# A change to a kernel

A Trainium2 kernel in raw Bass. Each change is traced through the code before it is run; then its result is given, and at the end why.

## The inputs

From the reference program:

~~~python
kernel_name = 'mk_gnn_resnorm_d1_gnn_r8_c26de4'
_drawn_inputs = setup_inputs
def setup_inputs(seed: int=0):
    np.random.seed(seed)
    _w = jnp.asarray
    def _rec_inputs():
        import jax
        import jax.numpy as jnp
        _gk = jax.random.key(seed)
        x = -0.000202 + 1 * jax.random.normal(jax.random.fold_in(_gk, 1), (6250, 128), jnp.float32)
        _s = jax.random.randint(jax.random.fold_in(_gk, 2), (100000,), 0, 6250, jnp.int32)
        _d = jax.random.randint(jax.random.fold_in(_gk, 3), (100000,), 0, 6250, jnp.int32)
        _loop = jnp.arange(6250, dtype=jnp.int32)
        src = jnp.concatenate([_s, _d, _loop])
        dst = jnp.concatenate([_d, _s, _loop])
        _o = jnp.argsort(dst, stable=True)
        src = src[_o]
        dst = dst[_o]
        edge_attr_64 = -7.08334e-05 + 0.999895 * jax.random.normal(jax.random.fold_in(_gk, 11), (206250, 64), jnp.float32)
        return (x, src, dst, edge_attr_64)
    x, src, dst, edge_attr_64 = _rec_inputs()
    def _L0_gnn_setup():
        import jax, jax.numpy as jnp
        import numpy as np
        N_NODES = 6250
        N_EDGES = 75000
        HIDDEN = 128
        N_RBF = 64
        key = jax.random.key(seed)
        ks = jax.random.split(key, 12)
        s = 1.0 / np.sqrt(HIDDEN)
        sr = 1.0 / np.sqrt(N_RBF)
        return {'h': jax.random.normal(ks[0], (N_NODES, HIDDEN), dtype=jnp.float32), 'rbf': jax.random.normal(ks[1], (N_EDGES, N_RBF), dtype=jnp.float32), 'edge_index': jax.random.randint(ks[2], (2, N_EDGES), 0, N_NODES, dtype=jnp.int64), 'We1': jax.random.uniform(ks[3], (N_RBF, HIDDEN), jnp.float32, -sr, sr), 'be1': jax.random.uniform(ks[4], (HIDDEN,), jnp.float32, -sr, sr), 'We2': jax.random.uniform(ks[5], (HIDDEN, HIDDEN), jnp.float32, -s, s), 'be2': jax.random.uniform(ks[6], (HIDDEN,), jnp.float32, -s, s), 'Wlin': jax.random.uniform(ks[7], (HIDDEN, HIDDEN), jnp.float32, -s, s), 'Wn1': jax.random.uniform(ks[8], (HIDDEN, HIDDEN), jnp.float32, -s, s), 'bn1': jax.random.uniform(ks[9], (HIDDEN,), jnp.float32, -s, s), 'Wn2': jax.random.uniform(ks[10], (HIDDEN, HIDDEN), jnp.float32, -s, s), 'bn2': jax.random.uniform(ks[11], (HIDDEN,), jnp.float32, -s, s)}
    _L0_gnn_all = _L0_gnn_setup()
    _L0_gnn_in = {k: v for k, v in _L0_gnn_all.items() if k in ('We1', 'be1', 'We2', 'be2', 'Wlin', 'Wn1', 'bn1', 'Wn2', 'bn2')}
    del _L0_gnn_all
    return {'x': x, 'src': src, 'dst': dst, 'edge_attr_64': edge_attr_64, 'L0_gnn_We1': _L0_gnn_in['We1'], 'L0_gnn_be1': _L0_gnn_in['be1'], 'L0_gnn_We2': _L0_gnn_in['We2'], 'L0_gnn_be2': _L0_gnn_in['be2'], 'L0_gnn_Wlin': _L0_gnn_in['Wlin'], 'L0_gnn_Wn1': _L0_gnn_in['Wn1'], 'L0_gnn_bn1': _L0_gnn_in['bn1'], 'L0_gnn_Wn2': _L0_gnn_in['Wn2'], 'L0_gnn_bn2': _L0_gnn_in['bn2']}
def setup_inputs(seed=0):
    import zlib
    import numpy as np
    out = dict(_drawn_inputs(seed))
    spreads = {}
    factors = {'L0_gnn_be1': 8.0, 'L0_gnn_be2': 3.746, 'L0_gnn_bn1': 6.283}
    for name, (base, spread) in spreads.items():
        noise = np.random.default_rng([zlib.crc32(name.encode()), seed]).standard_normal(out[name].shape)
        drawn = base * np.exp(spread * noise) if base else spread * noise
        out[name] = jnp.asarray(drawn.astype(out[name].dtype))
    for name, factor in factors.items():
        out[name] = (out[name] * factor).astype(out[name].dtype)
    return out
~~~

## The kernel

This version passes the check below. Lines that stand in the diff are not repeated here, as marked.

~~~python
from contextlib import ExitStack
import concourse.bass as bass
from concourse import mybir
P = 128
TILES = 4
# ... lines 6 to 13 stand in the diff
ACT = mybir.ActivationFunctionType
F32 = mybir.dt.float32
BF16 = mybir.dt.bfloat16
I32 = mybir.dt.int32
AX = mybir.AxisListType
def build_gnn_layer(nc, xT, x_rows, rbfT, srcT, dstT, first_dst,
                    We1, be1, We2, be2, Wlin, Wn1, bn1, Wn2, bn2, out):
    H = P
    NBLK = x_rows.shape[1] // H
    NPAD = P * NBLK
    NSUP = first_dst.shape[1]
    NCHUNK = rbfT.shape[0]
    K = rbfT.shape[1] // 2
    LOOPS = NSUP // BODY
# ... lines 28 to 36 stand in the diff
    with ctx:
        def sb(name, shape, dt):
            return ctx.enter_context(nc.sbuf_tensor(name, shape, dt))
        def sem(name):
            return ctx.enter_context(nc.semaphore(name))
        xT_h2T = sb("xT_h2T", [P, NPAD], F32)
        hl_y = sb("hl_y", [P, NBLK * H], F32)
        x_sb = sb("x_sb", [P, NBLK * H], F32)
        aggT = sb("aggT", [P, AGG_COLS], F32)
        rbf_sb = sb("rbf_sb", [P, 2, 2 * SUP], F32)
        idx_sb = sb("idx_sb", [P, 2, CHUNK * TILES], I32)
        hl_src = sb("hl_src", [P, BODY, TILES * H], F32)
        h1_sb = sb("h1_sb", [P, 2, SUP], F32)
        msg_sb = sb("msg_sb", [P, 2, TILES * H], F32)
        onehot = sb("onehot", [P, 2, TILES * WIN], F32)
        dst_i = sb("dst_i", [P, NSUP * TILES], I32)
# ... lines 53 to 60 stand in the diff
        Wlin_sb = sb("Wlin_sb", [P, H], F32)
        Wn1_sb = sb("Wn1_sb", [P, H], F32)
        Wn2_sb = sb("Wn2_sb", [P, H], F32)
        be1_sb = sb("be1_sb", [P, 1], F32)
        bn1_sb = sb("bn1_sb", [P, 1], F32)
        bias3 = sb("bias3", [3, 2, H], F32)
        part3 = sb("part3", [3, 3, 2, H], BF16)
        rest3 = sb("rest3", [3, 2, 2, H], F32)
        diff3 = sb("diff3", [3, 3], I32)
        eye3 = sb("eye3", [3, 3], F32)
        mix3 = sb("mix3", [3, 2, 2, H], F32)
        split_rows = sb("split_rows", [3, 2, ROWS * H], BF16)
        ones3 = sb("ones3", [3, P], BF16)
        ones_col = sb("ones_col", [P, 1], F32)
        iota_i = sb("iota_i", [P, WIN], I32)
        stats = sb("stats", [P, NBLK, 6], F32)
        mean_var = sb("mean_var", [P, NBLK, 2], F32)
        std = sb("std", [P, NBLK], F32)
        rstd = sb("rstd", [P, NBLK], F32)
        shift = sb("shift", [P, NBLK], F32)
        def bank(name):
# ... lines 82 to 90 stand in the diff
        weights_loaded = sem("weights_loaded")
        biases_loaded = sem("biases_loaded")
        dst_loaded = sem("dst_loaded")
        x_loaded = sem("x_loaded")
        consts_made = sem("consts_made")
        chain = sem("chain")
        hl_ready = sem("hl_ready")
        hl_out_act = sem("hl_out_act")
        hl_out_dve = sem("hl_out_dve")
        table_stored = sem("table_stored")
        split_ready = sem("split_ready")
        iota_ready = sem("iota_ready")
        missed_counted = sem("missed_counted")
        missed_summed = sem("missed_summed")
        flag_ready = sem("flag_ready")
        rbf_loaded = [sem("rbf_loaded0"), sem("rbf_loaded1")]
        idx_loaded = [sem("idx_loaded0"), sem("idx_loaded1")]
        gathered = [sem(f"gathered{i}") for i in range(BODY)]
        h1_ready = sem("h1_ready")
        silu_done = sem("silu_done")
        w_ready = sem("w_ready")
        onehot_ready = sem("onehot_ready")
        msg_ready = sem("msg_ready")
        agg_ready = sem("agg_ready")
        added = sem("added")
        p2_rbf = sem("p2_rbf")
        p2_idx = sem("p2_idx")
        p2_gathered = sem("p2_gathered")
        p2_h1 = sem("p2_h1")
        p2_silu = sem("p2_silu")
        p2_w = sem("p2_w")
        p2_msg = sem("p2_msg")
        p2_onehot = sem("p2_onehot")
        p2_agg = sem("p2_agg")
        p2_added = sem("p2_added")
        p2_moved = sem("p2_moved")
        p2_set = sem("p2_set")
        pass2_done = sem("pass2_done")
        o1_ready = sem("o1_ready")
        h2_ready = sem("h2_ready")
        o2_ready = sem("o2_ready")
        y_ready = sem("y_ready")
        stats_ready = sem("stats_ready")
        mv_ready = sem("mv_ready")
        var_ready = sem("var_ready")
        std_ready = sem("std_ready")
        ln_ready = sem("ln_ready")
        normed_dve = sem("normed_dve")
        normed_act = sem("normed_act")
        out_stored = sem("out_stored")
        def nth(it, j):
            return it * BODY + j
        def turn(it, j, period):
            return it * (BODY // period) + j // period + 1
        def rbf_of(j):
            slot, half, pair = (j // CHUNK) % 2, j % 2, (j % CHUNK) // 2
# ... lines 147 to 158 stand in the diff
            with eng.Fori(0, NSUP // CHUNK) as c:
                for j in range(CHUNK):
                    step(c, j)
# ... lines 162 to 171 stand in the diff
            per = -(-NBLK // XLOADS)
            for i in range(XLOADS):
                a, b = i * per * P, min(NBLK, (i + 1) * per) * P
                sp.dma_start(xT_h2T[:, a:b], xT[:, a:b]).then_inc(xT_loaded[i], 16)
            def load_chunk(c, slot):
# ... lines 177 to 187 stand in the diff
                    sp.wait_ge(gathered[half * CHUNK + j], it * (16 * TILES))
                sp.wait_ge(h1_ready, c * CHUNK - CHUNK)
                load_chunk(c, half)
            with sp.Fori(1, LOOPS) as it:
                next_chunk(it, 0)
# ... lines 193 to 215 stand in the diff
            pool.iota(diff3[:, :], [[1, 3]], base=0, channel_multiplier=-1).then_inc(consts_made, 1)
            pool.wait_ge(table_stored, 16 * NGRP)
            rows_used = pool.alloc_register("rows_used")
            pool.reg_mov(rows_used, 0)
            loads2 = pool.alloc_register("loads2")
            pool.reg_mov(loads2, 0)
            def gather(slot_tile, out_slot, t, done):
                pool.indirect_dma_start(
                    hl_src[:, out_slot, t * H:(t + 1) * H], None, hl_table[:, :],
                    bass.IndirectOffsetOnAxis(ap=slot_tile, axis=0)).then_inc(done, 16)
            def step(it, j):
                slot = (j // CHUNK) % 2
                if j % CHUNK == 0:
                    pool.wait_ge(idx_loaded[slot], turn(it, j, BODY) * 16)
                if not at_first(it, j, BODY):
                    pool.reg_add(rows_used, rows_used, 1)
                    pool.wait_ge(table_stored, 16 * NGRP)
                    pool.wait_ge(msg_ready, rows_used)
                for t in range(TILES):
                    col = (j % CHUNK) * TILES + t
                    gather(idx_sb[:, slot, col:col + 1], j, t, gathered[j])
            run(pool, step)
            def second():
                def step2(c, j):
                    pool.reg_add(loads2, loads2, 16)
                    pool.wait_ge(table_stored, 16 * NGRP)
                    pool.wait_ge(p2_idx, loads2)
                    for t in range(TILES):
                        gather(idx_sb[:, 0, t:t + 1], 0, t, p2_gathered)
                run_second(pool, step2)
            if_missed(pool, second)
        @block.scalar
        def _(act):
            act.dma_start(Wlin_sb[:, :], Wlin).then_inc(wlin_loaded, 16)
            act.dma_start(dst_i[:, :], dstT).then_inc(dst_loaded, 16)
            act.dma_start(first_bc[:, :], first_dst.partition_broadcast(P)).then_inc(dst_loaded, 16)
            for k, b in enumerate((be2, bn2)):
                act.dma_start(bias3[:, k, :], b.rearrange("(a h) -> a h", a=1).partition_broadcast(3))\
                   .then_inc(biases_loaded, 16)
            for half in range(2):
                act.dma_start(We1_sb[half * K:(half + 1) * K, :], We1).then_inc(weights_loaded, 16)
            for w_sb, w in ((We2_sb, We2), (Wn1_sb, Wn1), (Wn2_sb, Wn2)):
                act.dma_start(w_sb[:, :], w).then_inc(weights_loaded, 16)
            for b_sb, b in ((be1_sb, be1), (bn1_sb, bn1)):
                act.dma_start(b_sb[:, :], b.rearrange("(h a) -> h a", a=1)).then_inc(weights_loaded, 16)
            for g in range(0, NGRP, 2):
                b0, b1 = GROUPS[g]
                act.wait_ge(hl_ready, g + 1)
                act.activation(hl_y[:, b0 * H:b1 * H], four_banks[g % 4][:, 0:(b1 - b0) * H],
                               ACT.Copy).then_inc(hl_out_act, 1)
            act.wait_ge(weights_loaded, 16 * 7)
            def step(it, j):
                act.wait_ge(h1_ready, nth(it, j) + 1)
                if not at_first(it, j, 2):
# ... lines 270 to 276 stand in the diff
                    act.activation(h1_sb[:, 0, :], h1_ps[0][:, :], ACT.Silu,
# ... lines 278 to 297 stand in the diff
            pe.wait_ge(wlin_loaded, 16)
            for g, (b0, b1) in enumerate(GROUPS):
                if g >= 4:
                    pe.wait_ge(hl_out_act if g % 2 == 0 else hl_out_dve, g // 2 - 1)
                for b in range(b0, b1):
                    if b % per == 0:
                        pe.wait_ge(xT_loaded[b // per], 16)
                    last = pe.matmul(four_banks[g % 4][:, (b - b0) * H:(b - b0 + 1) * H],
# ... lines 306 to 312 stand in the diff
            pe.wait_ge(hl_out_act, (NGRP + 1) // 2)
            pe.wait_ge(hl_out_dve, NGRP // 2)
            def with_bias(ps, k, lhsTs, rhs, done):
                n = len(lhsTs)
                pe.matmul(ps[:, 0:n * H], ones3[:, :], split_rows[:, k, 0:n * H], start=True, stop=False)
                for t, lhsT in enumerate(lhsTs):
                    last = pe.matmul(ps[:, t * H:(t + 1) * H], lhsT, rhs, start=False, stop=(t == n - 1))
                last.then_inc(done, 1)
            def first_product(it, j):
                half = j % 2
                if (j % CHUNK) == 0:
                    pe.wait_ge(rbf_loaded[(j // CHUNK) % 2], turn(it, j, BODY) * 16)
                if not at_first(it, j, 2):
                    pe.wait_ge(silu_done, nth(it, j) - 1)
                pe.matmul(h1_ps[half][:, :], We1_sb[half * K:(half + 1) * K, :], rbf_of(j),
                          start=True, stop=True).then_inc(h1_ready, 1)
            def second_product(it, j):
                pe.wait_ge(silu_done, nth(it, j) + 1)
                if not at_first(it, j, 2):
                    pe.wait_ge(msg_ready, nth(it, j) - 1)
                with_bias(w_ps[j % 2], 0, [h1_sb[:, j % 2, t * P:(t + 1) * P] for t in range(TILES)],
# ... lines 334 to 340 stand in the diff
                pe.wait_ge(onehot_ready, nth(it, j) + 1)
                pe.wait_ge(msg_ready, nth(it, j) + 1)
                if not at_first(it, j, 2):
                    pe.wait_ge(added, nth(it, j) - 1)
                segment_sum(agg_ps[j % 2], j % 2, agg_ready)
            first_product(0, 0)
            first_product(0, 1)
            second_product(0, 0)
            def step(it, j):
                to_come = TAIL - j if isinstance(it, int) and it == LOOPS else BODY
                if to_come > 2:
                    first_product(it, j + 2)
# ... lines 353 to 359 stand in the diff
                    pe.wait_ge(p2_rbf, (n + 1) * 16)
                    pe.matmul(h1_ps[0][:, :], We1_sb[half * K:(half + 1) * K, :],
                              rbf_sb[half * K:(half + 1) * K, 0, 0:SUP], start=True, stop=True).then_inc(p2_h1, 1)
# ... lines 363 to 385 stand in the diff
            def link(ins):
                links[0] += 1
                ins.then_inc(chain, 1)
                dve.wait_ge(chain, links[0])
            dve.memset(ones_col[:, :], 1.0)
# ... lines 391 to 397 stand in the diff
            link(dve.tensor_tensor(rest3[:, 0, :, :], bias3[:, :, :], part3[:, 0, :, :], ALU.subtract))
            link(dve.tensor_copy(part3[:, 1, :, :], rest3[:, 0, :, :]))
            link(dve.tensor_tensor(rest3[:, 1, :, :], rest3[:, 0, :, :], part3[:, 1, :, :], ALU.subtract))
            link(dve.tensor_copy(part3[:, 2, :, :], rest3[:, 1, :, :]))
            link(dve.tensor_scalar(mix3[:, 0, :, :], part3[:, 0, :, :], eye3[:, 0:1], None, ALU.mult))
            link(dve.scalar_tensor_tensor(out=mix3[:, 1, :, :], in0=part3[:, 1, :, :], scalar=eye3[:, 1:2],
                                          in1=mix3[:, 0, :, :], op0=ALU.mult, op1=ALU.add))
            for k in range(2):
                rows = split_rows[:, k, :].rearrange("p (t h) -> p t h", t=ROWS)
                dve.scalar_tensor_tensor(
                    out=rows, in0=part3[:, 2, k, :].unsqueeze(1).to_broadcast([3, ROWS, H]), scalar=eye3[:, 2:3],
                    in1=mix3[:, 1, k, :].unsqueeze(1).to_broadcast([3, ROWS, H]),
                    op0=ALU.mult, op1=ALU.add).then_inc(split_ready, 1)
            dve.wait_ge(dst_loaded, 32)
            link(dve.tensor_tensor(rel[:, :].rearrange("p (s t) -> p s t", t=TILES),
                                   dst_i[:, :].rearrange("p (s t) -> p s t", t=TILES),
                                   first_bc[:, :].unsqueeze(2).to_broadcast([P, NSUP, TILES]), ALU.subtract))
# ... lines 415 to 429 stand in the diff
            def step(it, j):
                n, place = nth(it, j), j % 2
                if not at_first(it, j, 2):
                    dve.wait_ge(agg_ready, n - 1)
                make_onehot(place, rel[:, bass.ds(n * TILES, TILES)], onehot_ready)
                dve.wait_ge(w_ready, n + 1)
                dve.wait_ge(gathered[j], turn(it, j, BODY) * 16 * TILES)
                dve.tensor_tensor(msg_sb[:, place, :], w_ps[place][:, :], hl_src[:, j, :],
                                  ALU.mult).then_inc(msg_ready, 1)
                if not at_first(it, j, 1):
                    add_window(n - 1, 1 - place)
# ... lines 441 to 456 stand in the diff
                    dve.wait_ge(p2_gathered, (n + 1) * (16 * TILES))
                    dve.tensor_tensor(msg_sb[:, 0, :], w_ps[0][:, :], hl_src[:, 0, :], ALU.mult).then_inc(p2_msg, 1)
                    dve.tensor_copy(left[:, :], rel[:, bass.ds(n * TILES, TILES)]).then_inc(p2_set, 1)
# ... lines 460 to 504 stand in the diff
    import concourse.bacc as bacc
    from concourse.bass_utils import run_bass_kernel_spmd
    x, src, dst, rbf = (np.asarray(inputs[k]) for k in ("x", "src", "dst", "edge_attr_64"))
    nodes, hidden = x.shape
    edges, k = rbf.shape
    nblk = -(-nodes // P)
    nsup = -(-edges // SUP)
    nchunk = -(-nsup // CHUNK)
    more = nchunk * CHUNK * SUP - edges
    x_pad = np.concatenate([x, np.zeros((nblk * P - nodes, hidden), x.dtype)])
    assert nblk * P > nodes or edges == nsup * SUP
    src_pad = np.concatenate([src, np.full(more, min(nodes, nblk * P - 1), src.dtype)])
    dst_pad = np.concatenate([dst, np.full(more, dst[-1], dst.dtype)])[:nsup * SUP]
# ... lines 518 to 524 stand in the diff
        "dstT": dst_pad.reshape(nsup * TILES, P).T,
        "first_dst": dst_pad[::SUP].reshape(1, nsup),
    }
    for name in WEIGHTS:
        arrays[name] = np.asarray(inputs["L0_gnn_" + name])
    arrays = {f"in_{n}": np.ascontiguousarray(a) for n, a in arrays.items()}
# ... lines 531 to 537 stand in the diff
~~~

## The check

Each version is built for the chip and then run in the instruction-level simulator with its race detector on. The run must end, and the outputs must be finite and agree with the reference within bounds. A version can fail by a data race, a semaphore race, a deadlock, NaN or inf, wrong values, a read of memory that it has not written, or a refusal by the build. The simulator fills memory that was never written with NaN and refuses most reads of bytes that still belong to an earlier tile. The race detector takes semaphore waits and drains, with what follows from them, as order. Queue order serves between TensorE's matmuls and transposes, except in the row-tile case below; on another engine it does not order a compute instruction's write after an earlier compute instruction's read, whatever the distance. It also counts as data races, when nothing orders them, two engines on one PSUM bank and 32-partition quadrant, reads included; two matmuls from different row tiles of one tiling mode into one bank and quadrant; and two Pool instructions in which different Q7 cores both read or both write the same 16 partitions, the cores being counted from each operand's start partition. A wait on an engine's compute instruction covers its earlier compute instructions. Most reads of SBUF or PSUM bytes last written under another tensor's name are refused, padding included.

## Change 1, to the kernel above

~~~diff
--- before.py
+++ after.py
@@ -6,8 +6,9 @@
 SUP = TILES * P
 CHUNK = 4
 BODY = 8
-WIN = 128
+WIN = 64
 ROWS = 4
+SPLIT_AT = 3
 XLOADS = 4
 LN_EPS = 1e-05
 ALU = mybir.AluOpType
@@ -28,9 +29,17 @@
     TAIL = NSUP - LOOPS * BODY
     NGRP = -(-NBLK // ROWS)
     GROUPS = [(g * ROWS, min(NBLK, (g + 1) * ROWS)) for g in range(NGRP)]
-    AGG_COLS = max(NPAD, NPAD - 1 + WIN)
+    AGG_COLS = NPAD - 1 + WIN
     FAR = float(1 << 20)
     NWIN = -(-NPAD // WIN)
+    PARTS, done_groups = [], 0
+    for it in (LOOPS // 2 + 1, LOOPS - 1):
+        passed = (it * BODY + SPLIT_AT) * NPAD // NSUP - WIN
+        groups = max(done_groups, passed // (ROWS * P))
+        PARTS.append((it, done_groups, groups))
+        done_groups = groups
+    LAST_PART = (done_groups, NGRP)
+    assert 1 < PARTS[0][0] < PARTS[1][0] and all(g1 > g0 for _, g0, g1 in PARTS) and done_groups < NGRP
     assert K * 2 == P and LOOPS >= 2 and TAIL < CHUNK and BODY == 2 * CHUNK
     hl_table = nc.dram_tensor("hl_table", (NPAD, H), F32, kind="Internal").ap()
     ctx = ExitStack()
@@ -53,8 +62,10 @@
         first_bc = sb("first_bc", [P, NSUP], I32)
         rel = sb("rel", [P, NSUP * TILES], F32)
         missed = sb("missed", [P, NSUP * TILES], F32)
-        n_missed = sb("n_missed", [P, 1], F32)
+        below = sb("below", [P, NSUP * TILES], F32)
+        counts = sb("counts", [P, 2 + len(PARTS)], F32)
         any_missed = sb("any_missed", [1, 1], I32)
+        none_late = sb("none_late", [1, 1], I32)
         left = sb("left", [P, TILES], F32)
         We1_sb = sb("We1_sb", [P, H], F32)
         We2_sb = sb("We2_sb", [P, H], F32)
@@ -82,9 +93,12 @@
             return ctx.enter_context(nc.psum_tensor(name, [P, 512], F32))
         h1_ps = [bank("h1_ps0"), bank("h1_ps1")]
         w_ps = [bank("w_ps0"), bank("w_ps1")]
-        agg_ps = [bank("agg_ps0"), bank("agg_ps1")]
-        iota_ps = bank("iota_ps")
-        count_ps = bank("count_ps")
+        agg_bank = bank("agg_bank")
+        agg_ps = [agg_bank[:, 0:WIN], agg_bank[:, WIN:2 * WIN]]
+        node_ps = [bank("node_ps0"), bank("node_ps1")]
+        const_ps = bank("const_ps")
+        iota_ps = const_ps[:, 0:WIN]
+        count_ps = const_ps[:, WIN:WIN + 2]
         four_banks = h1_ps + w_ps
         xT_loaded = [sem(f"xT_loaded{i}") for i in range(XLOADS)]
         wlin_loaded = sem("wlin_loaded")
@@ -147,12 +161,21 @@
             return rbf_sb[half * K:(half + 1) * K, slot, pair * SUP:(pair + 1) * SUP]
         def at_first(it, j, n):
             return isinstance(it, int) and it == 0 and j < n
-        def run(eng, step):
-            for j in range(BODY):
-                step(0, j)
-            with eng.Fori(1, LOOPS) as it:
+        def run(eng, step, nodes=None, after=SPLIT_AT):
+            splits = [it for it, _, _ in PARTS] if nodes else []
+            for n, it in enumerate([0] + splits):
                 for j in range(BODY):
                     step(it, j)
+                    if n and j == after:
+                        nodes(n - 1)
+                end = (splits + [LOOPS])[n]
+                if end - it == 2:
+                    for j in range(BODY):
+                        step(it + 1, j)
+                elif end - it > 2:
+                    with eng.Fori(it + 1, end) as i:
+                        for j in range(BODY):
+                            step(i, j)
             for j in range(TAIL):
                 step(LOOPS, j)
         def run_second(eng, step):
@@ -162,10 +185,25 @@
             for j in range(NSUP % CHUNK):
                 step(NSUP // CHUNK, j)
         def if_missed(eng, body):
-            eng.wait_ge(flag_ready, 1)
+            eng.wait_ge(flag_ready, 2)
             flag = eng.value_load(any_missed[0:1, 0:1], min_val=0, max_val=1)
             with eng.If(flag > 0):
                 body()
+        def if_late(eng, late, body):
+            eng.wait_ge(flag_ready, 2)
+            flag = eng.value_load(none_late[0:1, 0:1], min_val=0, max_val=1)
+            with eng.If(flag < 1 if late else flag > 0):
+                body()
+        def nodes_of(eng, part):
+            def early(n):
+                if_late(eng, False, lambda: part(n, PARTS[n][1], PARTS[n][2], PARTS[n][0] * BODY + SPLIT_AT))
+            def rest():
+                def both():
+                    for n, (_, g0, g1) in enumerate(PARTS):
+                        part(n, g0, g1, None)
+                if_late(eng, True, both)
+                part(len(PARTS), *LAST_PART, None)
+            return early, rest
         block = ctx.enter_context(nc.Block())
         @block.sync
         def _(sp):
@@ -177,11 +215,12 @@
                 sp.dma_start(idx_sb[:, slot, :], srcT[c, :, :]).then_inc(idx_loaded[slot], 16)
                 sp.dma_start(rbf_sb[:, slot, :], rbfT[c, :, :]).then_inc(rbf_loaded[slot], 16)
             load_chunk(0, 0)
-            load_chunk(1, 1)
             table = hl_table.rearrange("(p b) h -> p (b h)", p=P)
             for g, (b0, b1) in enumerate(GROUPS):
                 sp.wait_ge(hl_out_act if g % 2 == 0 else hl_out_dve, g // 2 + 1)
                 sp.dma_start(table[:, b0 * H:b1 * H], hl_y[:, b0 * H:b1 * H]).then_inc(table_stored, 16)
+            load_chunk(1, 1)
+            sp.dma_start(x_sb[:, :], x_rows).then_inc(x_loaded, 16)
             def next_chunk(it, half):
                 c = it * 2 + half
                 for j in range(CHUNK):
@@ -193,23 +232,17 @@
                 next_chunk(it, 1)
             if TAIL:
                 next_chunk(LOOPS, 0)
-            sp.dma_start(x_sb[:, :], x_rows).then_inc(x_loaded, 16)
             def second():
                 sp.wait_ge(added, NSUP)
                 def step(c, j):
                     half, pair = j % 2, j // 2
-                    sp.wait_ge(p2_msg, c * CHUNK + j)
+                    sp.wait_ge(p2_msg, c * CHUNK + j + 1)
                     sp.dma_start(idx_sb[:, 0, 0:TILES],
                                  srcT[c, :, j * TILES:(j + 1) * TILES]).then_inc(p2_idx, 16)
                     sp.dma_start(rbf_sb[half * K:(half + 1) * K, 0, 0:SUP],
                                  rbfT[c, half * K:(half + 1) * K, pair * SUP:(pair + 1) * SUP]).then_inc(p2_rbf, 16)
                 run_second(sp, step)
             if_missed(sp, second)
-            out_v = out.rearrange("(p b) h -> p (b h)", p=P)
-            for g, (b0, b1) in enumerate(GROUPS):
-                sp.wait_ge(normed_dve if g % 2 == 0 else normed_act, g // 2 + 1)
-                sp.dma_start(out_v[:, b0 * H:b1 * H], hl_y[:, b0 * H:b1 * H]).then_inc(out_stored, 16)
-            sp.wait_ge(out_stored, 16 * NGRP)
         @block.gpsimd
         def _(pool):
             pool.iota(iota_i[:, :], [[1, WIN]], base=0, channel_multiplier=0).then_inc(consts_made, 1)
@@ -270,7 +303,26 @@
                     act.wait_ge(w_ready, nth(it, j) - 1)
                 act.activation(h1_sb[:, j % 2, :], h1_ps[j % 2][:, :], ACT.Silu,
                                bias=be1_sb[:, 0:1]).then_inc(silu_done, 1)
-            run(act, step)
+            def part(n, g0, g1, _):
+                for g in range(g0, g1):
+                    b0, b1 = GROUPS[g]
+                    act.wait_ge(o1_ready, g + 1)
+                    act.activation(xT_h2T[:, b0 * P:b1 * P], node_ps[g % 2][:, 0:(b1 - b0) * P], ACT.Silu,
+                                   bias=bn1_sb[:, 0:1]).then_inc(h2_ready, 1)
+                b0, b1 = GROUPS[g0][0], GROUPS[g1 - 1][1]
+                act.wait_ge(var_ready, n + 1)
+                act.activation(std[:, b0:b1], std[:, b0:b1], ACT.Sqrt).then_inc(std_ready, 1)
+                act.wait_ge(ln_ready, 2 * (n + 1))
+                for b in range((b0 + b1) // 2, b1):
+                    row = hl_y[:, b * H:(b + 1) * H]
+                    last = act.activation(row, row, ACT.Identity, bias=shift[:, b:b + 1],
+                                          scale=rstd[:, b:b + 1])
+                last.then_inc(normed_act, 1)
+                for done, c0, c1 in ((normed_dve, b0, (b0 + b1) // 2), (normed_act, (b0 + b1) // 2, b1)):
+                    act.wait_ge(done, n + 1)
+                    act.dma_start(out[:, c0 * H:c1 * H], hl_y[:, c0 * H:c1 * H]).then_inc(out_stored, 16)
+            early, rest = nodes_of(act, part)
+            run(act, step, early, SPLIT_AT + 2)
             def second():
                 def step2(c, j):
                     act.wait_ge(p2_h1, c * CHUNK + j + 1)
@@ -278,20 +330,8 @@
                                    bias=be1_sb[:, 0:1]).then_inc(p2_silu, 1)
                 run_second(act, step2)
             if_missed(act, second)
-            for g, (b0, b1) in enumerate(GROUPS):
-                act.wait_ge(o1_ready, g + 1)
-                act.activation(xT_h2T[:, b0 * P:b1 * P], four_banks[g % 4][:, 0:(b1 - b0) * P], ACT.Silu,
-                               bias=bn1_sb[:, 0:1]).then_inc(h2_ready, 1)
-            act.wait_ge(var_ready, 1)
-            act.activation(std[:, :], std[:, :], ACT.Sqrt).then_inc(std_ready, 1)
-            act.wait_ge(ln_ready, 2)
-            for g in range(1, NGRP, 2):
-                b0, b1 = GROUPS[g]
-                for b in range(b0, b1):
-                    row = hl_y[:, b * H:(b + 1) * H]
-                    last = act.activation(row, row, ACT.Identity, bias=shift[:, b:b + 1],
-                                          scale=rstd[:, b:b + 1])
-                last.then_inc(normed_act, 1)
+            rest()
+            act.wait_ge(out_stored, 16 * 2 * (len(PARTS) + 1))
         @block.tensor
         def _(pe):
             per = -(-NBLK // XLOADS)
@@ -306,7 +346,7 @@
                                      xT_h2T[:, b * P:(b + 1) * P], Wlin_sb[:, :], start=True, stop=True)
                 last.then_inc(hl_ready, 1)
             pe.wait_ge(missed_counted, 1)
-            pe.matmul(count_ps[0:1, 0:1], n_missed[:, :], ones_col[:, :], start=True, stop=True)\
+            pe.matmul(count_ps[0:1, :], ones_col[:, :], counts[:, 0:2], start=True, stop=True)\
               .then_inc(missed_summed, 1)
             pe.wait_ge(weights_loaded, 16 * 7)
             pe.wait_ge(split_ready, 3)
@@ -334,7 +374,7 @@
                           We2_sb[:, :], w_ready)
             def segment_sum(ps, place, done):
                 for t in range(TILES):
-                    last = pe.matmul(ps[:, 0:WIN], msg_sb[:, place, t * H:(t + 1) * H],
+                    last = pe.matmul(ps, msg_sb[:, place, t * H:(t + 1) * H],
                                      onehot[:, place, t * WIN:(t + 1) * WIN], start=(t == 0), stop=(t == TILES - 1))
                 last.then_inc(done, 1)
             def window_sum(it, j):
@@ -353,7 +393,27 @@
                 if to_come > 1:
                     second_product(it, j + 1)
                 window_sum(it, j)
-            run(pe, step)
+            def part(n, g0, g1, supertiles):
+                if supertiles:
+                    pe.wait_ge(added, supertiles)
+                else:
+                    pe.wait_ge(pass2_done, 1)
+                for g in range(g0, g1):
+                    if g >= g0 + 2:
+                        pe.wait_ge(h2_ready, g - 1)
+                    elif g0:
+                        pe.wait_ge(y_ready, g0)
+                    b0, b1 = GROUPS[g]
+                    pe.matmul(node_ps[g % 2][:, 0:(b1 - b0) * P], Wn1_sb[:, :], aggT[:, b0 * P:b1 * P],
+                              start=True, stop=True).then_inc(o1_ready, 1)
+                pe.wait_ge(h2_ready, g1)
+                for g in range(g0, g1):
+                    if g >= g0 + 2:
+                        pe.wait_ge(y_ready, g - 1)
+                    with_bias(node_ps[g % 2], 1, [xT_h2T[:, b * P:(b + 1) * P] for b in range(*GROUPS[g])],
+                              Wn2_sb[:, :], o2_ready)
+            early, rest = nodes_of(pe, part)
+            run(pe, step, early)
             def second():
                 def step2(c, j):
                     half, n = j % 2, c * CHUNK + j
@@ -363,23 +423,12 @@
                     pe.wait_ge(p2_silu, n + 1)
                     with_bias(w_ps[0], 0, [h1_sb[:, 0, t * P:(t + 1) * P] for t in range(TILES)], We2_sb[:, :], p2_w)
                     with pe.Fori(0, NWIN) as v:
-                        pe.wait_ge(p2_msg, n + 1)
+                        pe.wait_ge(p2_msg, n + 2)
                         pe.wait_ge(p2_onehot, n * NWIN + v + 1)
                         segment_sum(agg_ps[0], 0, p2_agg)
                 run_second(pe, step2)
             if_missed(pe, second)
-            pe.wait_ge(pass2_done, 1)
-            for g, (b0, b1) in enumerate(GROUPS):
-                if g >= 4:
-                    pe.wait_ge(h2_ready, g - 3)
-                pe.matmul(four_banks[g % 4][:, 0:(b1 - b0) * P], Wn1_sb[:, :], aggT[:, b0 * P:b1 * P],
-                          start=True, stop=True).then_inc(o1_ready, 1)
-            pe.wait_ge(h2_ready, NGRP)
-            for g, (b0, b1) in enumerate(GROUPS):
-                if g >= 4:
-                    pe.wait_ge(y_ready, g - 3)
-                with_bias(four_banks[g % 4], 1, [xT_h2T[:, b:b + NBLK * (P - 1) + 1:NBLK] for b in range(b0, b1)],
-                          Wn2_sb[:, :], o2_ready)
+            rest()
         @block.vector
         def _(dve):
             links = [0]
@@ -391,7 +440,7 @@
             dve.memset(ones3[:, :], 1.0).then_inc(split_ready, 1)
             link(dve.memset(aggT[:, :], 0.0))
             dve.wait_ge(consts_made, 2)
-            dve.tensor_copy(iota_ps[:, 0:WIN], iota_i[:, :]).then_inc(iota_ready, 1)
+            dve.tensor_copy(iota_ps, iota_i[:, :]).then_inc(iota_ready, 1)
             link(dve.tensor_scalar(eye3[:, :], diff3[:, :], 0.0, None, ALU.is_equal))
             dve.wait_ge(biases_loaded, 32)
             link(dve.tensor_copy(part3[:, 0, :, :], bias3[:, :, :]))
@@ -415,15 +464,22 @@
             link(dve.tensor_scalar(missed[:, :], rel[:, :], 0.0, None, ALU.is_lt))
             link(dve.scalar_tensor_tensor(out=missed[:, :], in0=rel[:, :], scalar=float(WIN), in1=missed[:, :],
                                           op0=ALU.is_ge, op1=ALU.add))
-            dve.tensor_reduce(n_missed[:, :], missed[:, :], AX.X, ALU.add).then_inc(missed_counted, 1)
+            link(dve.tensor_reduce(counts[:, 0:1], missed[:, :], AX.X, ALU.add))
+            for n, (it, _, g1) in enumerate(PARTS):
+                cols = slice((it * BODY + SPLIT_AT) * TILES, NSUP * TILES)
+                link(dve.tensor_scalar(below[:, cols], dst_i[:, cols], float(GROUPS[g1 - 1][1] * P), None, ALU.is_lt))
+                link(dve.tensor_reduce(counts[:, 2 + n:3 + n], below[:, cols], AX.X, ALU.add))
+            link(dve.tensor_tensor(counts[:, 1:2], counts[:, 2:3], counts[:, 3:4], ALU.add))
+            dve.tensor_tensor(counts[:, 1:2], counts[:, 1:2], counts[:, 0:1], ALU.add).then_inc(missed_counted, 1)
             for g in range(1, NGRP, 2):
                 b0, b1 = GROUPS[g]
                 dve.wait_ge(hl_ready, g + 1)
                 dve.tensor_copy(hl_y[:, b0 * H:b1 * H], four_banks[g % 4][:, 0:(b1 - b0) * H]).then_inc(hl_out_dve, 1)
             dve.wait_ge(missed_summed, 1)
             dve.tensor_scalar(any_missed[:, :], count_ps[0:1, 0:1], 0.0, None, ALU.is_gt).then_inc(flag_ready, 1)
+            dve.tensor_scalar(none_late[:, :], count_ps[0:1, 1:2], 0.0, None, ALU.is_equal).then_inc(flag_ready, 1)
             dve.wait_ge(iota_ready, 1)
-            iota = iota_ps[:, 0:WIN].unsqueeze(1).to_broadcast([P, TILES, WIN])
+            iota = iota_ps.unsqueeze(1).to_broadcast([P, TILES, WIN])
             def make_onehot(place, dst_cols, done):
                 dve.tensor_tensor(onehot[:, place, :].rearrange("p (t n) -> p t n", t=TILES), iota,
                                   dst_cols.unsqueeze(2).to_broadcast([P, TILES, WIN]), ALU.is_equal).then_inc(done, 1)
@@ -441,16 +497,49 @@
             def add_window(n, place):
                 start = dve.value_load(first_bc[0:1, bass.ds(n, 1)], min_val=0, max_val=NPAD - 1)
                 dve.wait_ge(agg_ready, n + 1)
-                dve.wait_ge(added, n)
+                if not (isinstance(n, int) and n == 0):
+                    dve.wait_ge(added, n)
                 cols = aggT[:, bass.ds(start, WIN)]
-                dve.tensor_tensor(cols, agg_ps[place][:, 0:WIN], cols, ALU.add).then_inc(added, 1)
-            run(dve, step)
+                dve.tensor_tensor(cols, agg_ps[place], cols, ALU.add).then_inc(added, 1)
+            def part(n, g0, g1, _):
+                dve.wait_ge(x_loaded, 16)
+                for g in range(g0, g1):
+                    b0, b1 = GROUPS[g]
+                    dve.wait_ge(o2_ready, g + 1)
+                    dve.scalar_tensor_tensor(out=hl_y[:, b0 * H:b1 * H], in0=x_sb[:, b0 * H:b1 * H], scalar=2.0,
+                                             in1=node_ps[g % 2][:, 0:(b1 - b0) * H],
+                                             op0=ALU.mult, op1=ALU.add).then_inc(y_ready, 1)
+                    dve.wait_ge(y_ready, g + 1)
+                    for b in range(b0, b1):
+                        last = dve.bn_stats(stats[:, b, :], hl_y[:, b * H:(b + 1) * H])
+                    last.then_inc(stats_ready, 1)
+                    dve.wait_ge(stats_ready, g + 1)
+                    for b in range(b0, b1):
+                        last = dve.bn_aggr(mean_var[:, b, :], stats[:, b, :])
+                last.then_inc(mv_ready, 1)
+                b0, b1 = GROUPS[g0][0], GROUPS[g1 - 1][1]
+                dve.wait_ge(mv_ready, n + 1)
+                dve.tensor_scalar(std[:, b0:b1], mean_var[:, b0:b1, 1], LN_EPS, None, ALU.add).then_inc(var_ready, 1)
+                dve.wait_ge(std_ready, n + 1)
+                dve.reciprocal(rstd[:, b0:b1], std[:, b0:b1]).then_inc(ln_ready, 1)
+                dve.wait_ge(ln_ready, 2 * n + 1)
+                dve.scalar_tensor_tensor(out=shift[:, b0:b1], in0=mean_var[:, b0:b1, 0], scalar=-1.0,
+                                         in1=rstd[:, b0:b1], op0=ALU.mult, op1=ALU.mult).then_inc(ln_ready, 1)
+                dve.wait_ge(ln_ready, 2 * n + 2)
+                for b in range(b0, (b0 + b1) // 2):
+                    row = hl_y[:, b * H:(b + 1) * H]
+                    last = dve.tensor_scalar(row, row, rstd[:, b:b + 1], shift[:, b:b + 1], ALU.mult, ALU.add)
+                last.then_inc(normed_dve, 1)
+            early, rest = nodes_of(dve, part)
+            run(dve, step, early)
             add_window(NSUP - 1, (NSUP - 1) % 2)
             dve.wait_ge(added, NSUP)
             def second():
                 link(dve.scalar_tensor_tensor(out=rel[:, :], in0=dst_i[:, :], scalar=FAR, in1=missed[:, :],
                                               op0=ALU.add, op1=ALU.mult))
                 link(dve.tensor_scalar(rel[:, :], rel[:, :], -FAR, None, ALU.add))
+                dve.sem_inc(p2_msg, 1)
+                dve.sem_inc(p2_moved, 1)
                 def step2(c, j):
                     n = c * CHUNK + j
                     dve.wait_ge(p2_w, n + 1)
@@ -460,45 +549,18 @@
                     with dve.Fori(0, NWIN) as v:
                         m = n * NWIN + v
                         dve.wait_ge(p2_set, n + 1)
-                        dve.wait_ge(p2_moved, m)
+                        dve.wait_ge(p2_moved, m + 1)
                         make_onehot(0, left[:, :], p2_onehot)
                         dve.wait_ge(p2_onehot, m + 1)
                         dve.tensor_scalar(left[:, :], left[:, :], float(-WIN), None, ALU.add).then_inc(p2_moved, 1)
                         dve.wait_ge(p2_agg, m + 1)
                         cols = aggT[:, bass.ds(v * WIN, WIN)]
-                        dve.tensor_tensor(cols, agg_ps[0][:, 0:WIN], cols, ALU.add).then_inc(p2_added, 1)
+                        dve.tensor_tensor(cols, agg_ps[0], cols, ALU.add).then_inc(p2_added, 1)
                         dve.wait_ge(p2_added, m + 1)
                 run_second(dve, step2)
             if_missed(dve, second)
             dve.sem_inc(pass2_done, 1)
-            dve.wait_ge(x_loaded, 16)
-            for g, (b0, b1) in enumerate(GROUPS):
-                dve.wait_ge(o2_ready, g + 1)
-                dve.scalar_tensor_tensor(out=hl_y[:, b0 * H:b1 * H], in0=x_sb[:, b0 * H:b1 * H], scalar=2.0,
-                                         in1=four_banks[g % 4][:, 0:(b1 - b0) * H],
-                                         op0=ALU.mult, op1=ALU.add).then_inc(y_ready, 1)
-                dve.wait_ge(y_ready, g + 1)
-                for b in range(b0, b1):
-                    last = dve.bn_stats(stats[:, b, :], hl_y[:, b * H:(b + 1) * H])
-                last.then_inc(stats_ready, 1)
-                dve.wait_ge(stats_ready, g + 1)
-                for b in range(b0, b1):
-                    last = dve.bn_aggr(mean_var[:, b, :], stats[:, b, :])
-            last.then_inc(mv_ready, 1)
-            dve.wait_ge(mv_ready, 1)
-            dve.tensor_scalar(std[:, :], mean_var[:, :, 1], LN_EPS, None, ALU.add).then_inc(var_ready, 1)
-            dve.wait_ge(std_ready, 1)
-            dve.reciprocal(rstd[:, :], std[:, :]).then_inc(ln_ready, 1)
-            dve.wait_ge(ln_ready, 1)
-            dve.scalar_tensor_tensor(out=shift[:, :], in0=mean_var[:, :, 0], scalar=-1.0, in1=rstd[:, :],
-                                     op0=ALU.mult, op1=ALU.mult).then_inc(ln_ready, 1)
-            dve.wait_ge(ln_ready, 2)
-            for g in range(0, NGRP, 2):
-                b0, b1 = GROUPS[g]
-                for b in range(b0, b1):
-                    row = hl_y[:, b * H:(b + 1) * H]
-                    last = dve.tensor_scalar(row, row, rstd[:, b:b + 1], shift[:, b:b + 1], ALU.mult, ALU.add)
-                last.then_inc(normed_dve, 1)
+            rest()
 WEIGHTS = ["We1", "be1", "We2", "be2", "Wlin", "Wn1", "bn1", "Wn2", "bn2"]
 def kernel(**inputs):
     import numpy as np
@@ -518,7 +580,7 @@
     rbf_pad = np.concatenate([rbf, np.zeros((more, k), rbf.dtype)])
     arrays = {
         "xT": x_pad.reshape(P, nblk, hidden).transpose(2, 1, 0).reshape(hidden, nblk * P),
-        "x_rows": x_pad.reshape(P, nblk * hidden),
+        "x_rows": x_pad.reshape(nblk, P, hidden).transpose(1, 0, 2).reshape(P, nblk * hidden),
         "rbfT": rbf_pad.reshape(nchunk, CHUNK // 2, 2, SUP, k).transpose(0, 2, 4, 1, 3)
                        .reshape(nchunk, 2 * k, CHUNK // 2 * SUP),
         "srcT": src_pad.reshape(nchunk, CHUNK * TILES, P).transpose(0, 2, 1),
@@ -531,7 +593,8 @@
     nc = bacc.Bacc("TRN2", target_bir_lowering=False, num_devices=1)
     args = [nc.dram_tensor(n, a.shape, mybir.dt.from_np(a.dtype), kind="ExternalInput").ap()
             for n, a in arrays.items()]
-    out = nc.dram_tensor("out_0", (nblk * P, hidden), F32, kind="ExternalOutput").ap()
+    out = nc.dram_tensor("out_0", (P, nblk * hidden), F32, kind="ExternalOutput").ap()
     build_gnn_layer(nc, *args, out)
     r = run_bass_kernel_spmd(nc, [arrays], core_ids=[0])
-    return r.results[0]["out_0"][:nodes]
+    rows = r.results[0]["out_0"].reshape(P, nblk, hidden).transpose(1, 0, 2).reshape(nblk * P, hidden)
+    return np.ascontiguousarray(rows[:nodes])
~~~

### Trace

1. The diff, in order.
 - Constants: `WIN` 128 to 64, new `SPLIT_AT`, `PARTS`, `LAST_PART`; `AGG_COLS`.
 - SBUF: `n_missed` becomes `counts` [P,4]; `below` and `none_late` are new.
 - PSUM: `agg_ps` becomes two 64-column slices of one `agg_bank`; `iota_ps` and `count_ps` share `const_ps`; `node_ps` gets two banks.
 - `run` is cut at the split iterations; `if_late` and `nodes_of` are new; `flag_ready` is awaited at 2.
 - SP: chunk 1 and `x_sb` load after the table stores; the output stores leave SP.
 - `p2_msg` and `p2_moved` are offset by one through `sem_inc`.
 - ACT, PE, DVE: the node phase becomes `part(n, g0, g1, ...)`, called early and at the end.
 - PE: the count matmul makes [1,2]. DVE: extra counts, a second flag, and no wait on `added` for window 0.
 - Host: `x_rows` and `out` use a block-major layout.

2. Sizes. 6250 nodes give NBLK = 49 and NPAD = 6272. 206250 edges over 512 give NSUP = 403, LOOPS = 50, TAIL = 3, NGRP = 13. For it = 26, 211*6272//403 = 3283, less 64 is 3219, and 3219//512 = 6. For it = 49, 395*6272//403 = 6147, less 64 is 6083, giving 11. `PARTS` = (26,0,6), (49,6,11) and `LAST_PART` = (11,13). The assertions hold: 1 < 26 < 49, and 11 < 13.

3. `run` with nodes: iteration 0, Fori(1,26), 26, Fori(27,49), 49 with end 50, so no further loop, then three tail steps. Every supertile appears once. Pool passes no nodes and gets 0, then Fori(1,50). Coverage is right.

4. PSUM total: h1 2, w 2, agg 1, node 2, const 1. That is 8 banks of 2 KiB, exactly the 16 KiB available.

5. `const_ps`. DVE writes `iota_ps`; PE later writes `count_ps` in the same bank. Can they meet? `missed_counted` is incremented by a DVE instruction after the iota copy, and a wait covers earlier instructions, so PE's `wait_ge(missed_counted, 1)` orders them. DVE reads the flags after `missed_summed`, and the one-hots follow. The matmul's `start=True` clears bits, not data, so the iota numbers survive. Operands `ones_col` [P,1] and `counts[:, 0:2]` give [1,2], and both count columns are written before. This place closes.

6. `agg_bank`. Do PE and DVE now touch one bank unordered? Before, the two places were separate banks. PE's side for supertile n is unchanged:
 `pe.wait_ge(onehot_ready, nth(it, j) + 1)`, `pe.wait_ge(msg_ready, nth(it, j) + 1)`, and for n >= 2 `pe.wait_ge(added, nth(it, j) - 1)`, then `segment_sum(agg_ps[j % 2], ...)`.
 DVE's step n makes the one-hot, increments `msg_ready` from the product, and only afterwards runs `add_window(n - 1, 1 - place)`, which waits for `agg_ready` n and reads `agg_ps[1 - place]`.

7. First trip, n = 1. PE needs `onehot_ready` 2 and `msg_ready` 2, with no wait on `added`. It then writes columns 64 to 127 of `agg_bank`. After the same product, DVE runs `add_window(0, 0)`, which needs `agg_ready` >= 1 from supertile 0's matmuls, and reads columns 0 to 63 of `agg_bank`. Nothing makes segment sum 1 await that read, since `added` becomes 1 only when it ends. Nothing makes the read await segment sum 1 either, since that gives `agg_ready` 2.

8. Middle trip, n = 100. PE waits for `added` >= 99, which completes window 98. DVE's `add_window(99)` raises `added` to 100 and waits for `agg_ready` >= 100, which supertile 99's matmuls give. Segment sum 100 and the addition of window 99 are both released by about the same `msg_ready` 101 point. They stay unordered. Last trip, n = 402: PE waits for 401 while DVE adds window 401, which gives 402. The same.

9. Could another PE wait order it indirectly? Ahead of `window_sum` n, `first_product` n+2 waits for `silu_done` and `second_product` n+1 for `silu_done` and `msg_ready` n. ACT waits on `h1_ready` and `w_ready` in the loop. None follows `added` n. `msg_ready` n+1 comes from a DVE instruction before the addition, so its coverage does not reach it. No line closes this.

10. Do disjoint columns excuse it? Both sides use partitions 0 to 127, all quadrants. The Trainium skill's PSUM page says that a TensorE write with a VectorE read in one bank and quadrant collides even on disjoint columns, and that guarding must be by bank × quadrant. The check counts this as a data race. The numbers of a serial run would survive: group n-1 is finished when group n's `start` clears the bank's bits.

11. Would a deadlock come first? PE's part 0 waits for `added` 211 after step 211; DVE's step 211 adds window 210, making exactly 211. ACT enters its part after step 213, which needs `h1_ready` 214. PE issued `first_product` 213 inside step 211, before its part, so this is met. In the part, `o1_ready`, `h2_ready`, `o2_ready` and `y_ready` form a ring two groups deep: group 2 of the first product awaits `h2_ready` 1, group 6 awaits `y_ready` 6. No cycle is seen.

12. Layout: node b*128+p sits in row p, block b of `x_rows` and the output, and in column b*128+p of `aggT`; the host undoes it. The gather table keeps its own p-major order with `xT`. An edge window spans about 16 nodes, below 64, and `none_late` guards the early parts. Values agree.

13. `hl_y` is rewritten by the early part long after the table stores, which gathers already awaited through `table_stored`; DVE saw `gathered`. `x_sb` is guarded by `x_loaded`. In pass 2, `p2_msg` starts at 1, matching `n + 2` on PE and `n + 1` on SP. These close.

14. Weighing: the only fault found is the shared aggregate bank, present from supertile 1 on every trip and lacking any ordering wait. It is met in the main loop well before the new node parts. The forecast is a data race by PSUM bank conflict between the segment-sum matmuls and the DVE window addition.

Verdict before the run: it fails with a data race (chance of passing: 4 in 100).

### Result

The version failed with a data race.

~~~text
PsumBankConflict: PSUM bank conflict (core 0): DVE READ(agg_bank) and the earlier PE WRITE(agg_bank) both use PSUM bank 4, partitions 0-31, and nothing orders them: the earlier instruction is PE instruction #77 and engine DVE is only synchronized with PE instructions through #67.
Prior Instruction I-1174 :  PE Matmult out=[dt.float32@agg_bank_set+64:[[512, 128], [1, 64]]] in=[dt.float32@onehot_set+448:[[512, 128], [1, 64]], dt.float32@msg_sb_set+896:[[1024, 128], [1, 128]]] start_tensor_calc=False stop_tensor_calc=True tile_size=(128, 128) tile_position=(0, 0)  update:S[agg_ready]++1
Current Instruction I-2436 : DVE TensorTensor out=[dt.float32@aggT_set:R[DVE_tmp_2439][[6335, 128], [1, 64]]] in=[dt.float32@agg_bank_set:[[512, 128], [1, 64]], dt.float32@aggT_set:R[DVE_tmp_2439][[6335, 128], [1, 64]]] op=AluOpType.add  update:S[added]++1
~~~

## Trying a fix

Steps 6 to 8 found this: PE #77 writes `agg_bank` from column 64, segment sum 1, while DVE reads columns from 0, window 0, synchronized only through #67. Segment sum n has to wait for `added` n, from supertile 1 on.

~~~diff
--- before.py
+++ after.py
@@ -381,6 +381,6 @@
                 pe.wait_ge(onehot_ready, nth(it, j) + 1)
                 pe.wait_ge(msg_ready, nth(it, j) + 1)
-                if not at_first(it, j, 2):
-                    pe.wait_ge(added, nth(it, j) - 1)
+                if not at_first(it, j, 1):
+                    pe.wait_ge(added, nth(it, j))
                 segment_sum(agg_ps[j % 2], j % 2, agg_ready)
             first_product(0, 0)
~~~

Segment sum n then follows the addition of window n-1, and that addition already waits for `agg_ready` n, so the two engines alternate on the bank. No deadlock: that addition also needs `msg_ready` n+1, whose `second_product` n PE issued one step earlier, before any node part too. PSUM stays at 8 banks, and pass 2 already alternates. The remaining risk is a second fault in the node parts, which the run never reached. Chance of passing: 85 in 100.

The patched version passed the check.

The pass confirms that the main loop needed this order, and that the new wait stops neither the loop nor the early node parts; it was not run on a chip. It cures the fault: both sides use all four quadrants of the one bank, so their accesses may not overlap at all. It gives up running segment sum n beside the addition of window n-1. A bank for each place would keep that overlap, but all eight are taken, so one would have to be freed.

## Why change 1 failed

The rule that decides the case is in the check and in the Trainium skill's PSUM page: TensorE and VectorE must be kept apart by bank × quadrant, even on disjoint columns. Before the change, separate banks `agg_ps0` and `agg_ps1` protected these lines; their waits guarded each place only. By that page, a run on a chip in which the accesses overlap ends with an error status, and the read mostly gets wrong data. Not run there.

The trace in hindsight. The forecast was right. Steps 6 and 7 decided it, and step 10 added the rule. The recounted numbers hold: 403 supertiles, splits at 6 and 11 groups, `added` 211 at the first early part, eight banks. The failing run had already passed the accesses to `const_ps` of step 5 without a report, but it stopped too early to settle steps 3, 11, 12 and 13. The patched version leaves the lines they rest on alone and passes in the simulator, which bears them out for the code that ran. Windows of about 16 nodes in 64 columns make it likely that pass 2 was skipped, so its offsets rest on reading.

To carry over. When buffers that two engines use are packed into one PSUM bank and share a 32-partition quadrant, check that every access by one engine, reads included, is ordered with every access by the other, whichever place it touches, since waits written for separate banks may guard only their own place.
